# A change to a kernel

A Trainium2 kernel in raw Bass. Each change is traced through the code before it is run; then its result is given, and at the end why.

## The inputs

From the reference program:

~~~python
kernel_name = 'mk_decoder_postln_d1_seqx_r4_2cb7d6'
~~~

The reference program's inputs, by name, type and shape:

~~~text
x: float32 [2, 512, 512]
ctx_2048: float32 [2, 1024, 512]
L0_attn_wq_codes: float32 [512, 2048]
L0_attn_wq_scales: float32 [16, 2048]
L0_attn_bq: float32 [2048]
L0_attn_wk_codes: float32 [512, 2048]
L0_attn_wk_scales: float32 [16, 2048]
L0_attn_bk: float32 [2048]
L0_attn_wv_codes: float32 [512, 2048]
L0_attn_wv_scales: float32 [16, 2048]
L0_attn_bv: float32 [2048]
L0_attn_wo_codes: float32 [2048, 512]
L0_attn_wo_scales: float32 [64, 512]
L0_attn_bo: float32 [512]
L0_xattn_W_qkv: float32 [1536, 512]
L0_xattn_W_o: float32 [512, 512]
L0_xattn_beta_q: float32 []
L0_xattn_beta_k: float32 []
L0_xattn_gate: float32 []
L0_xattn_log_tau: float32 []
L0_ffn_w_gate_up: float32 [4096, 512]
L0_ffn_w_down: float32 [512, 2048]
~~~

## The kernel

This version passes the check below. Parts that the changes do not touch are left out, as marked.

~~~python
from contextlib import ExitStack
import concourse.bass as bass
from concourse import mybir
F32 = mybir.dt.float32
F32R = mybir.dt.float32r
BF16 = mybir.dt.bfloat16
ALU = mybir.AluOpType
ACT = mybir.ActivationFunctionType
AX = mybir.AxisListType.X
NB, S, D = 2, 512, 512
NH, HD = 16, 128
SC = float(HD) ** -0.5
NK = 1024
TOPK = 54
NM = 16
EPS = 1e-5
class Queue:
    def __init__(self, sem):
        self.sem = sem
        self.items = []
        self.n = 0
    def add(self, fn, waits, inc):
        if inc:
            self.n += 1
        self.items.append((waits, fn, inc))
        return (self.sem, self.n)
    def emit(self, eng):
        reached = {}
        for waits, fn, inc in self.items:
            for sem, v in waits:
                if reached.get(id(sem), 0) < v:
                    reached[id(sem)] = v
                    eng.wait_ge(sem, v)
            if fn is None:
                continue
            ins = fn(eng)
            if inc:
                ins.then_inc(self.sem, 1)
def flat(ws):
    out = []
    for w in ws:
        if w is None:
            continue
        if isinstance(w, list):
            out += flat(w)
        else:
            out.append(w)
    return out
def decoder_layer(nc, xT, xn, wq, sq, wk, sk, wv, sv, wo, so, bqk, bv, bo,
                  xwq, xwo, ctxT, ctxn, scal, wg, wu, wd, out):
    with ExitStack() as top:
        def sem(name):
            return top.enter_context(nc.semaphore(name))
        pe, act, dve, pool = (Queue(sem(n)) for n in ("s_pe", "s_act", "s_dve", "s_pool"))
        sp = Queue(None)
        def op(q, fn, *waits):
            return q.add(fn, flat(waits), True)
        class Slot:
            def __init__(self, name):
                self.sem = sem(name)
                self.n = 0
            def load(self, dst, src, *waits):
                self.n += 1
                s = self.sem
                sp.add(lambda e: e.dma_start(dst, src).then_inc(s, 16), flat(waits), False)
                return (s, 16 * self.n)
        def mm(outp, pairs, *waits, start=True, stop=True):
            ws = flat(waits)
            k = len(pairs)
            for i, (a, b) in enumerate(pairs):
                st, sp_ = start and i == 0, stop and i == k - 1
                last = i == k - 1
                def f(e, a=a, b=b, st=st, sp_=sp_):
                    return e.matmul(outp, a, b, start=st, stop=sp_)
                tok = pe.add(f, ws if i == 0 else [], last)
            return tok
        def three(ah, al, bh, bl):
            return [(al, bh), (ah, bh), (ah, bl)]
        P = [top.enter_context(nc.psum_tensor(f"p{i}", [128, 512], F32)) for i in range(8)]
        def sbt(ctx, name, shape, dt=F32):
            return ctx.enter_context(nc.sbuf_tensor(name, shape, dt))
        acc = sbt(top, "acc", [128, 8, 512])
        ident = sbt(top, "ident", [128, 128])
        bqk_t = sbt(top, "bqk_t", [128, 32])
        bv_t = sbt(top, "bv_t", [128, 16])
        nms = sbt(top, "nms", [128, 4])
        rs = sbt(top, "rs", [128, 4])
        ri = sbt(top, "ri", [128, 4])
        eps_t = sbt(top, "eps_t", [128, 1])
        sc_t = sbt(top, "sc_t", [128, 4])
        cf = sbt(top, "cf", [128, 8])
        st6 = sbt(top, "st6", [128, 8, 6])
        mv = sbt(top, "mv", [128, 8, 2])
        sd = sbt(top, "sd", [128, 8])
        rstd = sbt(top, "rstd", [128, 8])
        m8 = sbt(top, "m8", [128, 2, 8])
# ... lines 97 to 100 left out
        t_id = op(pool, lambda e: e.affine_select(
            out=ident[:, :], in_=ident[:, :], compare_op=ALU.not_equal, fill=1.0, base=0,
            pattern=[[-1, 128]], channel_multiplier=1), t_id0)
        t_eps = op(pool, lambda e: e.memset(eps_t[:, :], EPS))
        R1 = sbt(top, "R1", [128, 3 * 4096], F32R)
        WV = sbt(top, "WV", [128, 2, 4, 512], F32R)
        V = sbt(top, "V", [128, 2, 2, 4, 512], F32R)
        XT = R1[:, 0:8192].rearrange("p (b x k c) -> p b x k c", b=2, x=2, k=4)
        WQK = R1[:, 8192:12288].rearrange("p (s w x k c) -> p s w x k c", s=2, w=2, x=2, k=4)
        ph1 = ExitStack()
        WO = sbt(ph1, "WO", [128, 2, 2, 2, 512], F32R)
        QK = sbt(ph1, "QK", [128, 2, 2, 2, 512], F32R)
        OT = sbt(ph1, "OT", [128, 4, 2, 512], F32R)
        PT = sbt(ph1, "PT", [128, 2, 4, 512], F32R)
        PR = sbt(ph1, "PR", [128, 3, 512])
        RAW = sbt(ph1, "RAW", [128, 4, 512])
        SCL = sbt(ph1, "SCL", [128, 4, 512])
        JK = sbt(ph1, "JK", [128, 2, 512], BF16)
        raw_s = [Slot(f"s_raw{i}") for i in range(4)]
        scl_s = [Slot(f"s_scl{i}") for i in range(4)]
        misc_s = Slot("s_misc")
        acc_s = Slot("s_acc")
        t_b = misc_s.load(bqk_t[:, :], bqk)
        t_b = misc_s.load(bv_t[:, :], bv)
        t_b = misc_s.load(sc_t[:, :], scal)
        T_BIAS = t_b
        raw_free = [None] * 4
        npiece = [0]
        W = {}
        pend = []
        def piece_a(key, hi, lo, src, ssrc, sview, free, em, el):
            n = npiece[0]
            npiece[0] += 1
# ... lines 134 to 148 left out
            pend.append(b)
        def flush():
            while pend:
                pend.pop(0)()
        def prep_qk(j, w, em=None, el=None):
            h, s = j % 16, j % 2
            src, ss = ((wq, sq), (wk, sk))[w]
            hi = WQK[:, s, w, 0].rearrange("p a c -> p (a c)")
            lo = WQK[:, s, w, 1].rearrange("p a c -> p (a c)")
            piece_a(("qk", j, w), hi, lo, src[h], bc8(ss, h), 128, T.get(("proj", j - 2, w)),
                    em or pool, el or pool)
        def bc8(ss, h):
            return ss[:, h * 128:(h + 1) * 128].unsqueeze(1).to_broadcast((16, 8, 128))
        def prep_v(G, kt, em=None, el=None):
            g = G % 4
            ssrc = sv[:, g * 512:(g + 1) * 512].unsqueeze(1).to_broadcast((16, 8, 512))
            piece_a(("v", G), WV[:, 0, kt], WV[:, 1, kt], wv[g, kt], ssrc, 512,
                    T.get(("vproj", G - 1)), em or pool, el or dve)
# ... lines 167 to 171 left out
        T = {}
        bank = [None] * 8
        nf = [0]
        def fbank():
            k = nf[0] % 3
            nf[0] += 1
            return k, P[5 + k][:, :]
        evac = []
        def proj_qk(j, w):
            b, s = j // 16, j % 2
            k, ps = fbank()
            pairs = []
            for kt in range(4):
                pairs += three(WQK[:, s, w, 0, kt], WQK[:, s, w, 1, kt], XT[:, b, 0, kt], XT[:, b, 1, kt])
            t = mm(ps, pairs, W[("qk", j, w)], T[("xt", b)], bank[5 + k])
            T[("proj", j, w)] = t
            bias = bqk_t[:, w * 16 + j % 16:w * 16 + j % 16 + 1]
            hi, lo = QK[:, s, w, 0], QK[:, s, w, 1]
            free = T.get(("S", 4 * (j - 2) + 3))
            th = op(act, lambda e: e.activation(hi, ps, ACT.Identity, bias=bias), t, free, T_BIAS)
            def lo_():
                tl = op(dve, lambda e: e.scalar_tensor_tensor(
                    out=lo, in0=ps, scalar=bias, in1=hi, op0=ALU.add, op1=ALU.subtract), th, free, T_BIAS)
                bank[5 + k] = [th, tl]
                T[("qk", j, w)] = [th, tl]
            evac.append(lo_)
        def proj_v(G, tt):
            b = G // 4
            k, ps = fbank()
            pairs = []
            for kt in range(4):
                c = slice(tt * 128, (tt + 1) * 128)
                pairs += three(XT[:, b, 0, kt, c], XT[:, b, 1, kt, c], WV[:, 0, kt], WV[:, 1, kt])
            t = mm(ps, pairs, W[("v", G)], T[("xt", b)], bank[5 + k])
            if tt == 3:
                T[("vproj", G)] = t
            hi, lo = V[:, G % 2, 0, tt], V[:, G % 2, 1, tt]
            free = T.get(("AV", 4 * (G - 1) - 1))
            th = op(act, lambda e: e.activation(hi, ps, ACT.Copy), t, free)
            def lo_():
                tl = op(dve, lambda e: e.tensor_tensor(lo, ps, hi, ALU.subtract), th, free)
                bank[5 + k] = [th, tl]
                T.setdefault(("v", G), []).extend([th, tl])
            evac.append(lo_)
        def proj_o(p, tt):
            k, ps = fbank()
            pairs = []
# ... lines 219 to 228 left out
                ta = op(dve, lambda e: e.tensor_tensor(a, ps, a, ALU.add), t, T[("acc", r)])
# ... lines 230 to 232 left out
        def scores(i):
            j, qt = divmod(i, 4)
            s = j % 2
            c = slice(qt * 128, (qt + 1) * 128)
            ps = P[i % 2][:, :]
            T[("S", i)] = mm(ps, three(QK[:, s, 0, 0, c], QK[:, s, 0, 1, c], QK[:, s, 1, 0], QK[:, s, 1, 1]),
                             T[("qk", j, 0)], T[("qk", j, 1)], T.get(("exp", i - 2)))
            m = nms[:, i % 4:i % 4 + 1]
            tm = op(dve, lambda e: e.tensor_scalar(JK[:, i % 2, :], ps, -SC, None, ALU.mult, ALU.min, accum_out=m),
                    T[("S", i)], T.get(("max", i - 2)), T.get(("exp", i - 4)))
            T[("max", i)] = tm
        def softexp(i):
            ps = P[i % 2][:, :]
            m = nms[:, i % 4:i % 4 + 1]
            T[("exp", i)] = op(act, lambda e: e.activation(
                PR[:, i % 3, :], ps, ACT.Exp, bias=m, scale=SC, accum_out=rs[:, i % 4:i % 4 + 1]),
                T[("max", i)], T.get(("T", i - 3)), T.get(("rec", i - 4)), T_PR if i < 4 else None)
        def recip(i):
            T[("rec", i)] = op(dve, lambda e: e.reciprocal(ri[:, i % 4:i % 4 + 1], rs[:, i % 4:i % 4 + 1]),
                               T[("exp", i)], T.get(("norm", i - 4)))
        def norm(i):
            p = PR[:, i % 3, :]
            T[("norm", i)] = op(dve, lambda e: e.tensor_scalar(p, p, ri[:, i % 4:i % 4 + 1], None, ALU.mult),
                                T[("rec", i)])
        def transp(i):
            j, qt = divmod(i, 4)
            tp = P[2 + i % 2][:, :]
            free = T.get(("Tev", i - 2))
            for kt in range(4):
                c = slice(kt * 128, (kt + 1) * 128)
                t = pe.add(lambda e, c=c: e.transpose(tp[:, c], PR[:, i % 3, c], ident[:, :]),
                           flat([T[("norm", i)], free, t_id]) if kt == 0 else [], kt == 3)
            T[("T", i)] = t
            c = slice(qt * 128, (qt + 1) * 128)
            tv = tp.rearrange("p (a c) -> p a c", a=4)
            hi, lo = PT[:, 0, :, c], PT[:, 1, :, c]
            fr = T.get(("AV", j - 1))
            th = op(act, lambda e: e.activation(hi, tv, ACT.Copy), t, fr)
            def lo_():
                tl = op(dve, lambda e: e.tensor_tensor(lo, tv, hi, ALU.subtract), th, fr)
                T[("Tev", i)] = [th, tl]
            evac.append(lo_)
        def av(j):
            G, hh = j // 4, j % 4
            c = slice(hh * 128, (hh + 1) * 128)
            pairs = []
            for kt in range(4):
                pairs += three(V[:, G % 2, 0, kt, c], V[:, G % 2, 1, kt, c], PT[:, 0, kt], PT[:, 1, kt])
            ps = P[4][:, :]
            t = mm(ps, pairs, T[("v", G)], [T[("Tev", 4 * j + q)] for q in range(4)], T.get(("ot", j - 1)))
            T[("AV", j)] = t
            bias = bv_t[:, j % 16:j % 16 + 1]
            hi, lo = OT[:, j % 4, 0], OT[:, j % 4, 1]
            fr = T.get(("woproj", j // 2 - 2))
            th = op(act, lambda e: e.activation(hi, ps, ACT.Identity, bias=bias), t, fr, T_BIAS)
            def lo_():
                tl = op(dve, lambda e: e.scalar_tensor_tensor(
                    out=lo, in0=ps, scalar=bias, in1=hi, op0=ALU.add, op1=ALU.subtract), th, fr, T_BIAS)
                T[("ot", j)] = [th, tl]
            evac.append(lo_)
        def evacs():
            while evac:
                evac.pop(0)()
        def load_x(b):
            for kt in range(4):
                n = npiece[0]
                npiece[0] += 1
                k = n % 4
                td = raw_s[k].load(RAW[:, k, :], xT[b][:, kt * 512:(kt + 1) * 512], raw_free[k])
                raw, hi, lo = RAW[:, k, :], XT[:, b, 0, kt], XT[:, b, 1, kt]
                th = op(act, lambda e, raw=raw, hi=hi: e.activation(hi, raw, ACT.Copy), td)
                tl = op(dve, lambda e, raw=raw, hi=hi, lo=lo: e.tensor_tensor(lo, raw, hi, ALU.subtract), th)
                raw_free[k] = tl
                T.setdefault(("xt", b), []).extend([th, tl])
        def ln(r):
            a = acc[:, r]
            t1 = op(dve, lambda e: e.bn_stats(st6[:, r, :], a), T[("acc", r)])
            t2 = op(dve, lambda e: e.bn_aggr(mv[:, r, :], st6[:, r, :]), t1)
            return t2
        def ln_sqrt(b, ts):
            v = mv[:, 4 * b:4 * b + 4, 1]
            t = op(act, lambda e: e.activation(sd[:, 4 * b:4 * b + 4], v, ACT.Sqrt, bias=eps_t[:, 0:1]), ts, t_eps)
            return op(dve, lambda e: e.reciprocal(rstd[:, 4 * b:4 * b + 4], sd[:, 4 * b:4 * b + 4]), t)
        def ln_apply(r, t):
            a = acc[:, r]
            T[("acc", r)] = op(dve, lambda e: e.tensor_scalar(
                a, a, mv[:, r, 0:1], rstd[:, r:r + 1], ALU.subtract, ALU.mult), t)
        def to_T(r, dst, k, free):
            tp = P[k][:, :]
            for kt in range(4):
                c = slice(kt * 128, (kt + 1) * 128)
                t = pe.add(lambda e, c=c: e.transpose(tp[:, c], acc[:, r, c], ident[:, :]),
                           flat([T[("acc", r)], bank[k], t_id]) if kt == 0 else [], kt == 3)
            c = slice((r % 4) * 128, (r % 4 + 1) * 128)
            tv = tp.rearrange("p (a c) -> p a c", a=4)
            hi, lo = dst[:, 0, :, c], dst[:, 1, :, c]
            th = op(act, lambda e: e.activation(hi, tv, ACT.Copy), t, free)
            tl = op(dve, lambda e: e.tensor_tensor(lo, tv, hi, ALU.subtract), th, free)
            bank[k] = [th, tl]
            return [th, tl]
        def layer_norm(b):
            ts = [ln(4 * b + i) for i in range(4)]
            t = ln_sqrt(b, ts)
            for i in range(4):
                ln_apply(4 * b + i, t)
        def layer_norm_each(r):
            t = ln(r)
            v = mv[:, r, 1:2]
            t = op(act, lambda e: e.activation(sd[:, r:r + 1], v, ACT.Sqrt, bias=eps_t[:, 0:1]), t, t_eps)
            t = op(dve, lambda e: e.reciprocal(rstd[:, r:r + 1], sd[:, r:r + 1]), t)
            ln_apply(r, t)
        def piece_s(key, hi, lo, src, free, el=pool):
            n = npiece[0]
            npiece[0] += 1
            k = n % 4
            td = raw_s[k].load(RAW[:, k, :], src, raw_free[k])
            raw = RAW[:, k, :]
            th = op(act, lambda e: e.activation(hi, raw, ACT.Copy), td, free)
            def b():
                tl = op(el, lambda e: e.tensor_tensor(lo, raw, hi, ALU.subtract), th, free)
                raw_free[k] = tl
                T.setdefault(key, []).extend([th, tl])
            pend.append(b)
        XW = WV
        QX = V
        X2T = R1[:, 0:4096].rearrange("p (x k c) -> p x k c", x=2, k=4)
        CT = R1[:, 4096:12288].rearrange("p (k x c) -> p k x c", k=4, x=2)
        def q_proj_tile(b, m, k):
            ps = P[k][:, :]
            c = slice(m * 128, (m + 1) * 128)
            pairs = []
            for kt in range(4):
                pairs += three(XW[:, 0, kt, c], XW[:, 1, kt, c], X2T[:, 0, kt], X2T[:, 1, kt])
            t = mm(ps, pairs, T[("xw",)], T[("x2t", b)], bank[k])
            hi, lo = QX[:, b, 0, m], QX[:, b, 1, m]
            fr = T[("AV", 27 + 4 * b)]
            th = op(act, lambda e: e.activation(hi, ps, ACT.Copy), t, fr)
            tl = op(dve, lambda e: e.tensor_tensor(lo, ps, hi, ALU.subtract), th, fr)
            bank[k] = [th, tl]
            T.setdefault(("qx", b), []).extend([th, tl])
            T[("qlast", b)] = t
        NJ = 32
        load_x(0)
        prep_qk(0, 0, dve, dve)
        prep_qk(0, 1, pool, dve)
        flush()
        for kt in range(4):
            prep_v(0, kt, dve if kt % 2 else pool, dve)
            flush()
        t_acc = acc_s.load(acc[:, :, :], xn)
        t_bo = misc_s.load(PR[:, 2, :], bo.to_broadcast((128, 512)))
        for r in range(8):
            T[("acc", r)] = op(pool, lambda e, r=r: e.tensor_tensor(acc[:, r], acc[:, r], PR[:, 2, :], ALU.add),
                               t_acc, t_bo)
        T_PR = T[("acc", 7)]
        proj_qk(0, 0)
        proj_qk(0, 1)
        evacs()
        for tt in range(4):
            proj_v(0, tt)
            evacs()
        prep_qk(1, 0)
# ... lines 395 to 405 left out
        t2 = op(act, lambda e: e.activation(cf[:, 1:2], lt, ACT.Exp))
# ... lines 407 to 409 left out
        tb = op(dve, lambda e: e.tensor_scalar(cf[:, 5:6], cf[:, 3:4], bq_, None, ALU.mult), t)
        t = op(dve, lambda e: e.scalar_tensor_tensor(out=cf[:, 6:7], in0=cf[:, 4:5], scalar=bk_,
                                                     in1=cf[:, 5:6], op0=ALU.mult, op1=ALU.add), ta, tb)
        T_CF = op(dve, lambda e: e.tensor_scalar(cf[:, 7:8], cf[:, 6:7], cf[:, 1:2], float(D) ** -0.5,
                                                 ALU.mult, ALU.mult), t, t2)
        nct = [0]
        for i in range(4 * NJ):
# ... lines 417 to 420 left out
                proj_qk(j + 1, qt)
            if i + 1 < 4 * NJ:
                norm(i + 1)
            if qt == 0 and j > 0:
                av(j - 1)
            if qt >= 2 and j >= 2:
                proj_o(j // 2 - 1, 2 * (j % 2) + qt - 2)
# ... lines 428 to 430 left out
                    proj_v(g1, j % 4 - 1)
                if (j % 4, qt) == (3, 3):
                    proj_v(g1, 3)
            transp(i)
            if i + 2 < 4 * NJ:
                scores(i + 2)
            evacs()
# ... lines 438 to 448 left out
            for f in todo:
                f()
                while len(pend) > 1:
                    pend.pop(0)()
            if j == 10 and qt == 3:
                flush()
                load_x(1)
            if j == 18:
                if qt == 0:
                    t_ln = [ln(r) for r in range(4)]
                elif qt == 1:
                    t_ln = ln_sqrt(0, t_ln)
                else:
                    ln_apply(2 * qt - 4, t_ln)
                    ln_apply(2 * qt - 3, t_ln)
            if j == 19:
                k, _ = fbank()
                T.setdefault(("x2t", 0), []).extend(to_T(qt, X2T, 5 + k, None))
            if j == 29:
                piece_s(("xw",), XW[:, 0, qt], XW[:, 1, qt], xwq[:, qt], T[("vproj", 7)])
            if j == 31:
                k, _ = fbank()
                q_proj_tile(0, qt, 5 + k)
            if j >= 30 and j * 4 + qt >= 122:
                for u in range(2) if qt >= 2 or j == 31 else ():
                    n = nct[0]
                    if n < 8:
                        nct[0] += 1
                        kt, c = n // 2, slice((n % 2) * 512, (n % 2 + 1) * 512)
                        piece_s(("ct", 0), CT[:, kt, 0, c], CT[:, kt, 1, c], ctxT[0][:, kt, c],
                                T[("proj", 31, 1)])
                        while len(pend) > 1:
                            pend.pop(0)()
        flush()
        av(NJ - 1)
        evacs()
        for tt in range(4):
            proj_o(NJ // 2 - 1, tt)
            evacs()
        ph1.close()
        ends = [(q.sem, q.n) for q in (pe, act, dve, pool)]
        for q in (pe, act, dve, pool, sp):
            q.add(None, ends, False)
        ph2 = ExitStack()
        WF = sbt(ph2, "WF", [128, 4, 2, 512], F32R)
        CN = sbt(ph2, "CN", [128, 2, 2, 512], F32R)
        PX = sbt(ph2, "PX", [128, 2, 8, 512], F32R)
        SX = sbt(ph2, "SX", [128, 4, 1024])
        WX = sbt(ph2, "WX", [128, 2, 1024])
        RW = sbt(ph2, "RW", [128, 4, 512])
        SG = sbt(ph2, "SG", [128, 2, 512])
        OX = X2T
        WD = R1[:, 4096:7168].rearrange("p (s x c) -> p s x c", s=3, x=2)
        X3T = V[:, 0]
        HH = R1[:, 7168:9216].rearrange("p (s x c) -> p s x c", s=2, x=2)
# ... lines 504 to 506 left out
        nr = [0]
        def split(hi, lo, src, free, el=pool):
            k = nr[0] % 4
            nr[0] += 1
            td = rw_s[k].load(RW[:, k, :], src, rw_free[k])
            raw = RW[:, k, :]
            th = op(act, lambda e: e.activation(hi, raw, ACT.Copy), td, free)
            tl = op(el, lambda e: e.tensor_tensor(lo, raw, hi, ALU.subtract), th, free)
            rw_free[k] = tl
            return [th, tl]
        def load_ct(b, free):
            r = []
            for kt in range(4):
                for hf in range(2):
                    c = slice(hf * 512, (hf + 1) * 512)
                    r += split(CT[:, kt, 0, c], CT[:, kt, 1, c], ctxT[b][:, kt, c], free)
            T[("ct", b)] = r
        def xscores(b, qt):
            n = 4 * b + qt
            sl = n % 4
            tk = []
            for hf in range(2):
                k = 2 * (n % 2) + hf
                ps = P[k][:, :]
                c, cc = slice(qt * 128, (qt + 1) * 128), slice(hf * 512, (hf + 1) * 512)
                pairs = []
                for m in range(4):
                    pairs += three(QX[:, b, 0, m, c], QX[:, b, 1, m, c], CT[:, m, 0, cc], CT[:, m, 1, cc])
                t = mm(ps, pairs, T[("qx", b)], T[("ct", b)], bank[k])
                T[("sx", b)] = t
                o = SX[:, sl, cc]
                t = op(act, lambda e, o=o, ps=ps: e.activation(o, ps, ACT.Copy, scale=cf[:, 7:8]), t, T_CF,
                       T.get(("mask", n - 4)))
                bank[k] = t
                tk.append(t)
            T[("s", n)] = tk
        def topk(n):
            s = SX[:, n % 4, :]
            wk_ = WX[:, n % 2, :]
            src, t = s, T[("s", n)]
            tmr = tn = None
            m = m8[:, n % 2, :]
            for r in range(7):
                t = op(dve, lambda e, src=src: e.max(m, src), t, tmr, tn, T.get(("mask", n - 2)))
                if r == 0:
                    tn = op(dve, lambda e: e.tensor_scalar(nmx[:, n:n + 1], m[:, 0:1], -1.0, None, ALU.mult), t)
                yield
                if r < 6:
                    tmr = op(dve, lambda e, src=src: e.match_replace(wk_, m, src, -3.0e38), t,
                             T.get(("TX", n - 2)))
                    src = wk_
                    yield
            te = op(act, lambda e: e.activation(wk_, s, ACT.Exp, bias=nmx[:, n:n + 1]), t, tn)
            yield
            thr = m8[:, n % 2, 5:6]
            tk = op(dve, lambda e: e.scalar_tensor_tensor(out=wk_, in0=s, scalar=thr, in1=wk_, op0=ALU.is_ge,
                                                          op1=ALU.mult, accum_out=rsx[:, n:n + 1]), te)
            T[("mask", n)] = tk
            yield
            t = op(dve, lambda e: e.reciprocal(rix[:, n:n + 1], rsx[:, n:n + 1]), tk)
            T[("px", n)] = op(dve, lambda e: e.tensor_scalar(wk_, wk_, rix[:, n:n + 1], None, ALU.mult), t)
            yield
        def transx(n, ks):
            qt = n % 4
            c = slice(qt * 128, (qt + 1) * 128)
            for hf in range(2):
                k = ks[hf % len(ks)]
                tp = P[k][:, :]
                for a in range(4):
                    cs = slice(hf * 512 + a * 128, hf * 512 + (a + 1) * 128)
                    cd = slice(a * 128, (a + 1) * 128)
                    t = pe.add(lambda e, cs=cs, cd=cd, tp=tp: e.transpose(tp[:, cd], WX[:, n % 2, cs], ident[:, :]),
                               flat([T[("px", n)], bank[k]]) if a == 0 else [], a == 3)
                tv = tp.rearrange("p (a c) -> p a c", a=4)
                hi, lo = PX[:, 0, 4 * hf:4 * hf + 4, c], PX[:, 1, 4 * hf:4 * hf + 4, c]
                fr = T.get(("avx", n // 4 - 1))
                th = op(act, lambda e, hi=hi, tv=tv: e.activation(hi, tv, ACT.Copy), t, fr)
                tl = op(dve, lambda e, hi=hi, lo=lo, tv=tv: e.tensor_tensor(lo, tv, hi, ALU.subtract), th, fr)
                bank[k] = [th, tl]
                T.setdefault(("ptx", n // 4), []).extend([th, tl])
            T[("TX", n)] = t
        cn_free = [None] * 2
        def load_cn(b, kt):
            k = kt % 2
            T[("cn", b, kt)] = split(CN[:, k, 0], CN[:, k, 1], ctxn[b, kt], cn_free[k])
        def avx(b, w_o):
            for kt in range(8):
                for m in range(4):
                    c = slice(m * 128, (m + 1) * 128)
                    t = mm(P[m][:, :], three(CN[:, kt % 2, 0, c], CN[:, kt % 2, 1, c], PX[:, 0, kt], PX[:, 1, kt]),
                           T[("cn", b, kt)], T[("ptx", b)], bank[m] if kt == 0 else None,
                           start=kt == 0, stop=kt == 7)
                    if kt == 7:
                        T[("avm", m)] = t
                cn_free[kt % 2] = t
                if kt + 2 < 8:
                    load_cn(b, kt + 2)
            T[("avx", b)] = t
            ot = []
            for m in range(4):
                hi, lo, ps = OX[:, 0, m], OX[:, 1, m], P[m][:, :]
                fr = T.get(("ox_free",))
                th = op(act, lambda e, hi=hi, ps=ps: e.activation(hi, ps, ACT.Copy), T[("avm", m)], fr)
                tl = op(dve, lambda e, hi=hi, lo=lo, ps=ps: e.tensor_tensor(lo, ps, hi, ALU.subtract), th, fr)
                bank[m] = [th, tl]
                ot += [th, tl]
            for tt in range(4):
                r = 4 * b + tt
                k = 4 + tt % 4
                ps = P[k][:, :]
                c = slice(tt * 128, (tt + 1) * 128)
                pairs = []
                for m in range(4):
                    pairs += three(OX[:, 0, m, c], OX[:, 1, m, c], XW[:, 0, m], XW[:, 1, m])
                t = mm(ps, pairs, w_o, ot, bank[k])
                a = acc[:, r]
                ta = op(dve, lambda e, a=a, ps=ps: e.tensor_tensor(a, ps, a, ALU.add), t, T[("acc", r)])
                bank[k] = ta
                T[("acc", r)] = ta
            T[("ox_free",)] = t
        gu_free = [None] * 2
        wd_free = [None] * 3
        def load_gu(n):
            m, s = n % NM, n % 2
            T[("gu", n)] = [split(WF[:, 2 * s + i, 0], WF[:, 2 * s + i, 1], src, gu_free[s])
                            for i, src in enumerate((wg[m], wu[m]))]
        def load_wd(n):
            T[("wd", n)] = split(WD[:, n % 3, 0], WD[:, n % 3, 1], wd[n % NM], [wd_free[n % 3], T[("sx", 1)]])
        def ffn(b, weave):
            x3 = T[("x3", b)]
            def gu(n):
                m, s = n % NM, n % 2
                tg = []
                for i in range(2):
                    k = 4 + (2 * n + i) % 3
                    ps = P[k][:, :]
                    pairs = []
                    for kt in range(4):
                        c = slice(kt * 128, (kt + 1) * 128)
                        pairs += three(WF[:, 2 * s + i, 0, c], WF[:, 2 * s + i, 1, c], X3T[:, 0, kt], X3T[:, 1, kt])
                    tg.append((mm(ps, pairs, T[("gu", n)][i], x3, bank[k]), ps, k))
                (t0, g, kg), (t1, u, ku) = tg
                T[("x3_free",)] = gu_free[s] = t1
                hf = SG[:, s, :]
                ts = op(act, lambda e: e.activation(hf, g, ACT.Silu), t0, T.get(("hl", n - 2)))
                bank[kg] = ts
                th = op(dve, lambda e: e.tensor_tensor(hf, u, hf, ALU.mult), t1, ts)
                bank[ku] = th
                T[("hf", n)] = th
                fr = T.get(("down", n - 2))
                hi, lo = HH[:, s, 0, :], HH[:, s, 1, :]
                a = op(act, lambda e: e.activation(hi, hf, ACT.Copy), th, fr, T[("sx", 1)])
                c = op(dve, lambda e: e.tensor_tensor(lo, hf, hi, ALU.subtract), a, fr)
                T[("hl", n)] = [a, c]
            def down(n):
                m, s = n % NM, n % 2
                for tt in range(4):
                    c = slice(tt * 128, (tt + 1) * 128)
                    t = mm(P[tt][:, :], three(HH[:, s, 0, c], HH[:, s, 1, c], WD[:, n % 3, 0], WD[:, n % 3, 1]),
                           T[("hl", n)], T[("wd", n)], bank[tt] if m == 0 else None,
                           start=m == 0, stop=m == NM - 1)
                    if m == NM - 1:
                        T[("dn", tt)] = t
                T[("down", n)] = t
                wd_free[n % 3] = t
            for m in range(NM + 1):
                n = NM * b + m
                if m < NM:
                    gu(n)
                if m < NM and n + 2 < 2 * NM:
                    load_gu(n + 2)
                weave(m)
                if m > 0:
                    down(n - 1)
                    if n + 2 < 2 * NM:
                        load_wd(n + 2)
            for tt in range(4):
                r = 4 * b + tt
                a, ps = acc[:, r], P[tt][:, :]
                ta = op(dve, lambda e, a=a, ps=ps: e.tensor_tensor(a, ps, a, ALU.add), T[("dn", tt)], T[("acc", r)])
                bank[tt] = ta
                T[("acc", r)] = ta
        tb = [4, 5]
        def topk_all():
            g = [topk(n) for n in range(8)]
            for _ in range(13):
                next(g[0])
                yield
            for n in range(8):
                next(g[n])
                nx = g[n + 1] if n < 7 else None
                for _ in range(2):
                    if nx:
                        next(nx)
                        yield
                next(g[n])
                if nx:
                    next(nx)
                    yield
                next(g[n])
                transx(n, list(tb))
                yield
                if nx:
                    for _ in range(10):
                        next(nx)
                        yield
        gen = topk_all()
        def run(k):
            for _ in range(k):
                next(gen, None)
        xscores(0, 0)
        layer_norm(1)
        load_cn(0, 0)
        load_cn(0, 1)
        xscores(0, 1)
        run(2)
        T[("x2t", 1)] = []
        for i in range(4):
            T[("x2t", 1)] += to_T(4 + i, X2T, 6 + i % 2, T[("qlast", 0)])
            run(1)
        for m in range(4):
            q_proj_tile(1, m, 6 + m % 2)
            run(2)
        T[("ox_free",)] = T[("qlast", 1)]
        w_o = []
        for kt in range(4):
            w_o += split(XW[:, 0, kt], XW[:, 1, kt], xwo[:, kt], T[("qlast", 1)])
        xscores(0, 2)
        xscores(0, 3)
        load_ct(1, T[("sx", 0)])
        run(5)
        xscores(1, 0)
        run(16)
        xscores(1, 1)
        run(16)
        load_gu(0)
        load_gu(1)
        xscores(1, 2)
        while ("px", 3) not in T:
            run(1)
        avx(0, w_o)
        xscores(1, 3)
        load_wd(0)
        load_wd(1)
        load_wd(2)
        load_cn(1, 0)
        load_cn(1, 1)
        def x3(b):
            T[("x3", b)] = []
            for i in range(4):
                layer_norm_each(4 * b + i)
            for i in range(4):
                T[("x3", b)] += to_T(4 * b + i, X3T, 6 + i % 2, [T.get(("x3_free",)), T[("sx", 0)]])
        x3(0)
        tb[:] = [7]
        def weave(m):
            run(4)
        ffn(0, weave)
        run(1000)
        avx(1, w_o)
        x3(1)
        for i in range(4):
            layer_norm_each(i)
            out_s.load(out[i], acc[:, i], T[("acc", i)])
        ffn(1, lambda m: None)
        for i in range(4, 8):
            layer_norm_each(i)
# ... lines 774 to 778 left out
        def _(e):
            sp.emit(e)
        @block.tensor
        def _(e):
            pe.emit(e)
        @block.vector
        def _(e):
            dve.emit(e)
        @block.scalar
        def _(e):
            act.emit(e)
        @block.gpsimd
        def _(e):
            pool.emit(e)
def kernel(**inputs):
# ... lines 794 to 797 left out
    a = {k: np.asarray(v) for k, v in inputs.items()}
    def qk(w):
        return w.reshape(16, 4, 8, 16, 128).transpose(3, 0, 2, 1, 4).reshape(16, 128, 512)
    def rows(w):
        return w.reshape(4, 128, -1).transpose(1, 0, 2)
    x, ctx = a["x"], a["ctx_2048"]
    gu = a["L0_ffn_w_gate_up"]
    def inner(w):
        return w.reshape(16, 128, 4, 128).transpose(0, 3, 2, 1).reshape(16, 128, 512)
# ... lines 807 to 826 left out
    for name, v in arrays.items():
        v = np.ascontiguousarray(v)
        sent["in_" + name] = v
        args[name] = nc.dram_tensor("in_" + name, v.shape, mb.dt.from_np(v.dtype), kind="ExternalInput").ap()
    args["out"] = nc.dram_tensor("out_x", (8, 128, 512), mb.dt.float32, kind="ExternalOutput").ap()
# ... lines 832 to 835 left out
~~~

## The check

Each version is built for the chip and then run in the instruction-level simulator with its race detector on. The run must end, and the outputs must be finite and agree with the reference within bounds. A version can fail by a data race, a semaphore race, a deadlock, NaN or inf, wrong values, a read of memory that it has not written, or a refusal by the build. The simulator fills memory that was never written with NaN and refuses most reads of bytes that still belong to an earlier tile.

## Change 1, to the kernel above

~~~diff
--- before.py
+++ after.py
@@ -64,7 +64,7 @@
                 s = self.sem
                 sp.add(lambda e: e.dma_start(dst, src).then_inc(s, 16), flat(waits), False)
                 return (s, 16 * self.n)
-        def mm(outp, pairs, *waits, start=True, stop=True):
+        def mm(outp, pairs, *waits, start=True, stop=True, at={}):
             ws = flat(waits)
             k = len(pairs)
             for i, (a, b) in enumerate(pairs):
@@ -72,7 +72,7 @@
                 last = i == k - 1
                 def f(e, a=a, b=b, st=st, sp_=sp_):
                     return e.matmul(outp, a, b, start=st, stop=sp_)
-                tok = pe.add(f, ws if i == 0 else [], last)
+                tok = pe.add(f, (ws if i == 0 else []) + flat(at.get(i, [])), last)
             return tok
         def three(ah, al, bh, bl):
             return [(al, bh), (ah, bh), (ah, bl)]
@@ -86,6 +86,7 @@
         nms = sbt(top, "nms", [128, 4])
         rs = sbt(top, "rs", [128, 4])
         ri = sbt(top, "ri", [128, 4])
+        dm = sbt(top, "dm", [128, 1])
         eps_t = sbt(top, "eps_t", [128, 1])
         sc_t = sbt(top, "sc_t", [128, 4])
         cf = sbt(top, "cf", [128, 8])
@@ -115,6 +116,7 @@
         PR = sbt(ph1, "PR", [128, 3, 512])
         RAW = sbt(ph1, "RAW", [128, 4, 512])
         SCL = sbt(ph1, "SCL", [128, 4, 512])
+        BO = sbt(ph1, "BO", [128, 512])
         JK = sbt(ph1, "JK", [128, 2, 512], BF16)
         raw_s = [Slot(f"s_raw{i}") for i in range(4)]
         scl_s = [Slot(f"s_scl{i}") for i in range(4)]
@@ -183,7 +185,8 @@
             pairs = []
             for kt in range(4):
                 pairs += three(WQK[:, s, w, 0, kt], WQK[:, s, w, 1, kt], XT[:, b, 0, kt], XT[:, b, 1, kt])
-            t = mm(ps, pairs, W[("qk", j, w)], T[("xt", b)], bank[5 + k])
+            xt = T[("xt", b)]
+            t = mm(ps, pairs, W[("qk", j, w)], bank[5 + k], at={3 * a: xt[2 * a:2 * a + 2] for a in range(4)})
             T[("proj", j, w)] = t
             bias = bqk_t[:, w * 16 + j % 16:w * 16 + j % 16 + 1]
             hi, lo = QK[:, s, w, 0], QK[:, s, w, 1]
@@ -202,7 +205,8 @@
             for kt in range(4):
                 c = slice(tt * 128, (tt + 1) * 128)
                 pairs += three(XT[:, b, 0, kt, c], XT[:, b, 1, kt, c], WV[:, 0, kt], WV[:, 1, kt])
-            t = mm(ps, pairs, W[("v", G)], T[("xt", b)], bank[5 + k])
+            wv_ = W[("v", G)]
+            t = mm(ps, pairs, T[("xt", b)], bank[5 + k], at={3 * a: wv_[2 * a:2 * a + 2] for a in range(4)})
             if tt == 3:
                 T[("vproj", G)] = t
             hi, lo = V[:, G % 2, 0, tt], V[:, G % 2, 1, tt]
@@ -246,7 +250,7 @@
             m = nms[:, i % 4:i % 4 + 1]
             T[("exp", i)] = op(act, lambda e: e.activation(
                 PR[:, i % 3, :], ps, ACT.Exp, bias=m, scale=SC, accum_out=rs[:, i % 4:i % 4 + 1]),
-                T[("max", i)], T.get(("T", i - 3)), T.get(("rec", i - 4)), T_PR if i < 4 else None)
+                T[("max", i)], T.get(("T", i - 3)), T.get(("rec", i - 4)))
         def recip(i):
             T[("rec", i)] = op(dve, lambda e: e.reciprocal(ri[:, i % 4:i % 4 + 1], rs[:, i % 4:i % 4 + 1]),
                                T[("exp", i)], T.get(("norm", i - 4)))
@@ -307,8 +311,15 @@
         def ln(r):
             a = acc[:, r]
             t1 = op(dve, lambda e: e.bn_stats(st6[:, r, :], a), T[("acc", r)])
-            t2 = op(dve, lambda e: e.bn_aggr(mv[:, r, :], st6[:, r, :]), t1)
-            return t2
+            return op(dve, lambda e: e.bn_aggr(mv[:, r, :], st6[:, r, :]), t1)
+        def ln_stats(r, st):
+            last = st.pop("last", None)
+            if r is not None:
+                a = acc[:, r]
+                st["last"] = (r, op(dve, lambda e: e.bn_stats(st6[:, r, :], a), T[("acc", r)]))
+            if last:
+                q, tq = last
+                st.setdefault("t", []).append(op(dve, lambda e: e.bn_aggr(mv[:, q, :], st6[:, q, :]), tq))
         def ln_sqrt(b, ts):
             v = mv[:, 4 * b:4 * b + 4, 1]
             t = op(act, lambda e: e.activation(sd[:, 4 * b:4 * b + 4], v, ACT.Sqrt, bias=eps_t[:, 0:1]), ts, t_eps)
@@ -317,7 +328,7 @@
             a = acc[:, r]
             T[("acc", r)] = op(dve, lambda e: e.tensor_scalar(
                 a, a, mv[:, r, 0:1], rstd[:, r:r + 1], ALU.subtract, ALU.mult), t)
-        def to_T(r, dst, k, free):
+        def to_T(r, dst, k, free, into):
             tp = P[k][:, :]
             for kt in range(4):
                 c = slice(kt * 128, (kt + 1) * 128)
@@ -327,14 +338,11 @@
             tv = tp.rearrange("p (a c) -> p a c", a=4)
             hi, lo = dst[:, 0, :, c], dst[:, 1, :, c]
             th = op(act, lambda e: e.activation(hi, tv, ACT.Copy), t, free)
-            tl = op(dve, lambda e: e.tensor_tensor(lo, tv, hi, ALU.subtract), th, free)
-            bank[k] = [th, tl]
-            return [th, tl]
-        def layer_norm(b):
-            ts = [ln(4 * b + i) for i in range(4)]
-            t = ln_sqrt(b, ts)
-            for i in range(4):
-                ln_apply(4 * b + i, t)
+            def lo_():
+                tl = op(dve, lambda e: e.tensor_tensor(lo, tv, hi, ALU.subtract), th, free)
+                bank[k] = [th, tl]
+                into.extend([th, tl])
+            return lo_
         def layer_norm_each(r):
             t = ln(r)
             v = mv[:, r, 1:2]
@@ -372,19 +380,18 @@
             T.setdefault(("qx", b), []).extend([th, tl])
             T[("qlast", b)] = t
         NJ = 32
+        prep_qk(0, 0, pool, dve)
+        flush()
         load_x(0)
-        prep_qk(0, 0, dve, dve)
         prep_qk(0, 1, pool, dve)
         flush()
         for kt in range(4):
             prep_v(0, kt, dve if kt % 2 else pool, dve)
             flush()
         t_acc = acc_s.load(acc[:, :, :], xn)
-        t_bo = misc_s.load(PR[:, 2, :], bo.to_broadcast((128, 512)))
-        for r in range(8):
-            T[("acc", r)] = op(pool, lambda e, r=r: e.tensor_tensor(acc[:, r], acc[:, r], PR[:, 2, :], ALU.add),
-                               t_acc, t_bo)
-        T_PR = T[("acc", 7)]
+        t_bo = misc_s.load(BO[:, :], bo.to_broadcast((128, 512)))
+        def add_bo(r):
+            T[("acc", r)] = op(pool, lambda e: e.tensor_tensor(acc[:, r], acc[:, r], BO[:, :], ALU.add), t_acc, t_bo)
         proj_qk(0, 0)
         proj_qk(0, 1)
         evacs()
@@ -421,6 +428,8 @@
                 proj_qk(j + 1, qt)
             if i + 1 < 4 * NJ:
                 norm(i + 1)
+            if qt == 3:
+                transp(i)
             if qt == 0 and j > 0:
                 av(j - 1)
             if qt >= 2 and j >= 2:
@@ -431,7 +440,8 @@
                     proj_v(g1, j % 4 - 1)
                 if (j % 4, qt) == (3, 3):
                     proj_v(g1, 3)
-            transp(i)
+            if qt < 3:
+                transp(i)
             if i + 2 < 4 * NJ:
                 scores(i + 2)
             evacs()
@@ -453,6 +463,8 @@
             if j == 10 and qt == 3:
                 flush()
                 load_x(1)
+            if j in (1, 5):
+                add_bo(j - 1 + qt)
             if j == 18:
                 if qt == 0:
                     t_ln = [ln(r) for r in range(4)]
@@ -463,7 +475,7 @@
                     ln_apply(2 * qt - 3, t_ln)
             if j == 19:
                 k, _ = fbank()
-                T.setdefault(("x2t", 0), []).extend(to_T(qt, X2T, 5 + k, None))
+                to_T(qt, X2T, 5 + k, None, T.setdefault(("x2t", 0), []))()
             if j == 29:
                 piece_s(("xw",), XW[:, 0, qt], XW[:, 1, qt], xwq[:, qt], T[("vproj", 7)])
             if j == 31:
@@ -482,9 +494,12 @@
         flush()
         av(NJ - 1)
         evacs()
+        st = {}
         for tt in range(4):
             proj_o(NJ // 2 - 1, tt)
             evacs()
+            ln_stats(4 + tt, st)
+        ln_stats(None, st)
         ph1.close()
         ends = [(q.sem, q.n) for q in (pe, act, dve, pool)]
         for q in (pe, act, dve, pool, sp):
@@ -523,6 +538,9 @@
             T[("ct", b)] = r
         def xscores(b, qt):
             n = 4 * b + qt
+            if ("s", n) in T:
+                return
+            assert n < 4 or ("mask", n - 4) in T
             sl = n % 4
             tk = []
             for hf in range(2):
@@ -566,30 +584,30 @@
             t = op(dve, lambda e: e.reciprocal(rix[:, n:n + 1], rsx[:, n:n + 1]), tk)
             T[("px", n)] = op(dve, lambda e: e.tensor_scalar(wk_, wk_, rix[:, n:n + 1], None, ALU.mult), t)
             yield
-        def transx(n, ks):
+        def transx(n, hf, k):
             qt = n % 4
             c = slice(qt * 128, (qt + 1) * 128)
-            for hf in range(2):
-                k = ks[hf % len(ks)]
-                tp = P[k][:, :]
-                for a in range(4):
-                    cs = slice(hf * 512 + a * 128, hf * 512 + (a + 1) * 128)
-                    cd = slice(a * 128, (a + 1) * 128)
-                    t = pe.add(lambda e, cs=cs, cd=cd, tp=tp: e.transpose(tp[:, cd], WX[:, n % 2, cs], ident[:, :]),
-                               flat([T[("px", n)], bank[k]]) if a == 0 else [], a == 3)
-                tv = tp.rearrange("p (a c) -> p a c", a=4)
-                hi, lo = PX[:, 0, 4 * hf:4 * hf + 4, c], PX[:, 1, 4 * hf:4 * hf + 4, c]
-                fr = T.get(("avx", n // 4 - 1))
-                th = op(act, lambda e, hi=hi, tv=tv: e.activation(hi, tv, ACT.Copy), t, fr)
-                tl = op(dve, lambda e, hi=hi, lo=lo, tv=tv: e.tensor_tensor(lo, tv, hi, ALU.subtract), th, fr)
+            tp = P[k][:, :]
+            for a in range(4):
+                cs = slice(hf * 512 + a * 128, hf * 512 + (a + 1) * 128)
+                cd = slice(a * 128, (a + 1) * 128)
+                t = pe.add(lambda e, cs=cs, cd=cd: e.transpose(tp[:, cd], WX[:, n % 2, cs], ident[:, :]),
+                           flat([T[("px", n)], bank[k]]) if a == 0 else [], a == 3)
+            tv = tp.rearrange("p (a c) -> p a c", a=4)
+            hi, lo = PX[:, 0, 4 * hf:4 * hf + 4, c], PX[:, 1, 4 * hf:4 * hf + 4, c]
+            fr = T.get(("avx", n // 4 - 1))
+            th = op(act, lambda e: e.activation(hi, tv, ACT.Copy), t, fr)
+            T[("TX", n)] = t
+            def lo_():
+                tl = op(dve, lambda e: e.tensor_tensor(lo, tv, hi, ALU.subtract), th, fr)
                 bank[k] = [th, tl]
                 T.setdefault(("ptx", n // 4), []).extend([th, tl])
-            T[("TX", n)] = t
+            return lo_
         cn_free = [None] * 2
         def load_cn(b, kt):
             k = kt % 2
             T[("cn", b, kt)] = split(CN[:, k, 0], CN[:, k, 1], ctxn[b, kt], cn_free[k])
-        def avx(b, w_o):
+        def avx(b, w_o, between):
             for kt in range(8):
                 for m in range(4):
                     c = slice(m * 128, (m + 1) * 128)
@@ -610,6 +628,10 @@
                 tl = op(dve, lambda e, hi=hi, lo=lo, ps=ps: e.tensor_tensor(lo, ps, hi, ALU.subtract), th, fr)
                 bank[m] = [th, tl]
                 ot += [th, tl]
+            op(act, lambda e: e.activation(dm[:, 0:1], eps_t[:, 0:1], ACT.Sqrt), t_eps, T.get(("dm",)))
+            T[("dm",)] = (act.sem, act.n)
+            between()
+            st = {}
             for tt in range(4):
                 r = 4 * b + tt
                 k = 4 + tt % 4
@@ -623,7 +645,21 @@
                 ta = op(dve, lambda e, a=a, ps=ps: e.tensor_tensor(a, ps, a, ALU.add), t, T[("acc", r)])
                 bank[k] = ta
                 T[("acc", r)] = ta
+                ln_stats(r, st)
             T[("ox_free",)] = t
+            ln_stats(None, st)
+            tn = ln_sqrt(b, st["t"])
+            T[("x3", b)] = []
+            los = []
+            for i in range(4):
+                ln_apply(4 * b + i, tn)
+                los.append(to_T(4 * b + i, X3T, 4 + i, [T.get(("x3_free",)), T[("sx", 0)]], T[("x3", b)]))
+                if i == 2:
+                    los.pop(0)()
+            for f in los:
+                f()
+            op(act, lambda e: e.activation(dm[:, 0:1], eps_t[:, 0:1], ACT.Silu), t_eps, T[("dm",)])
+            T[("dm",)] = (act.sem, act.n)
         gu_free = [None] * 2
         wd_free = [None] * 3
         def load_gu(n):
@@ -687,43 +723,54 @@
                 bank[tt] = ta
                 T[("acc", r)] = ta
         tb = [4, 5]
+        def stream(first):
+            for n in range(first, 8, 2):
+                if ("s", n) not in T:
+                    xscores(n // 4, n % 4)
+                yield from topk(n)
+                lo0 = transx(n, 0, tb[0])
+                yield
+                if len(tb) > 1:
+                    lo1 = transx(n, 1, tb[1])
+                    lo0()
+                else:
+                    lo0()
+                    yield
+                    yield
+                    lo1 = transx(n, 1, tb[0])
+                yield
+                lo1()
         def topk_all():
-            g = [topk(n) for n in range(8)]
-            for _ in range(13):
-                next(g[0])
+            ab = [stream(0), stream(1)]
+            for _ in range(3):
+                next(ab[0])
                 yield
-            for n in range(8):
-                next(g[n])
-                nx = g[n + 1] if n < 7 else None
-                for _ in range(2):
-                    if nx:
-                        next(nx)
+            while ab:
+                for g in list(ab)[::-1]:
+                    try:
+                        next(g)
                         yield
-                next(g[n])
-                if nx:
-                    next(nx)
-                    yield
-                next(g[n])
-                transx(n, list(tb))
-                yield
-                if nx:
-                    for _ in range(10):
-                        next(nx)
-                        yield
+                    except StopIteration:
+                        ab.remove(g)
         gen = topk_all()
         def run(k):
             for _ in range(k):
                 next(gen, None)
+        def until(*key):
+            while key not in T:
+                next(gen)
         xscores(0, 0)
-        layer_norm(1)
+        tn = ln_sqrt(1, st["t"])
+        for r in range(4, 8):
+            ln_apply(r, tn)
         load_cn(0, 0)
         load_cn(0, 1)
+        T[("x2t", 1)] = []
+        los = [to_T(4 + i, X2T, 4 + i, T[("qlast", 0)], T[("x2t", 1)]) for i in range(4)]
+        for f in los:
+            f()
         xscores(0, 1)
-        run(2)
-        T[("x2t", 1)] = []
-        for i in range(4):
-            T[("x2t", 1)] += to_T(4 + i, X2T, 6 + i % 2, T[("qlast", 0)])
-            run(1)
+        run(5)
         for m in range(4):
             q_proj_tile(1, m, 6 + m % 2)
             run(2)
@@ -734,37 +781,26 @@
         xscores(0, 2)
         xscores(0, 3)
         load_ct(1, T[("sx", 0)])
-        run(5)
+        until("mask", 0)
         xscores(1, 0)
-        run(16)
+        until("mask", 1)
         xscores(1, 1)
-        run(16)
         load_gu(0)
         load_gu(1)
+        until("mask", 2)
         xscores(1, 2)
-        while ("px", 3) not in T:
+        while len(T.get(("ptx", 0), [])) < 16:
             run(1)
-        avx(0, w_o)
-        xscores(1, 3)
+        avx(0, w_o, lambda: xscores(1, 3))
         load_wd(0)
         load_wd(1)
         load_wd(2)
         load_cn(1, 0)
         load_cn(1, 1)
-        def x3(b):
-            T[("x3", b)] = []
-            for i in range(4):
-                layer_norm_each(4 * b + i)
-            for i in range(4):
-                T[("x3", b)] += to_T(4 * b + i, X3T, 6 + i % 2, [T.get(("x3_free",)), T[("sx", 0)]])
-        x3(0)
         tb[:] = [7]
-        def weave(m):
-            run(4)
-        ffn(0, weave)
+        ffn(0, lambda m: run(4))
         run(1000)
-        avx(1, w_o)
-        x3(1)
+        avx(1, w_o, lambda: None)
         for i in range(4):
             layer_norm_each(i)
             out_s.load(out[i], acc[:, i], T[("acc", i)])
~~~

### Trace

1. Hunks in order.
- `mm` gains `at`, extra waits before pair i.
- `dm` [128,1] and `BO` [128,512] are allocated.
- `proj_qk` and `proj_v` spread the xt and wv tokens by kt.
- `softexp` loses `T_PR`.
- `ln_stats` is added. `to_T` returns a deferred `lo_` that sets `bank[k]`.
- Start-up puts `prep_qk(0, 0)` before `load_x(0)`. The bo load goes to BO, and the adds become `add_bo(r)` at j 1 and 5.
- `transp(i)` is earlier at qt 3. Statistics of rows 4..7 join the last `proj_o`.
- `xscores` gets a guard and an assert. `transx` does one half per call and defers its low part.
- `avx` takes `between` and does the norm, `to_T` into banks 4..7, and dummy activations on `dm`.
- `topk_all` becomes two interleaved `stream` generators; the driver uses `until`; `tb` is still [4, 5], then [7].

2. `at`: does token 2a belong to kt a? `load_x` extends `[th, tl]` per kt, and three pairs per kt make pair 3a the first of kt a. For x this matches. The W lists are filled in `piece_a`, partly left out; nothing printed contradicts eight tokens in kt order. PE matmuls start and complete in order.

3. BO and `T_PR`: bo no longer lies in PR, so `softexp` needs no wait for it. `add_bo` waits `t_acc, t_bo`. j=1 gives r = 0..3, j=5 gives r = 4..7. The first `proj_o` is at j=2, qt=2, and rows 4..7 are first due at j=18, so the keys exist. The Pool reads of BO end before `ends` passes, so phase 2 may reuse the bytes.

4. Space. Large top tensors: 16384 + 49152 + 16384 + 32768 = 114688. Phase 1: 65536 + 6144 + 8192 + 8192 + 2048, plus BO 2048 = 92160. Phase 2: 16384 + 8192 + 32768 + 16384 + 8192 + 8192 + 4096 = 94208. Phase 2 stays the peak at 208896, and printed small tensors bring about 1.2 KiB more. The peak grows by `dm` alone, 4 bytes plus padding, against about 208 KiB usable per the Trainium skill's SBUF page. It fits.

5. Start-up slots: pieces are n=0 qk, 1..4 x, 5 qk, 6..9 v. n=4 reuses RAW slot 0 and waits `raw_free[0]`, which the preceding `flush()` has set if `piece_a` sets it as `piece_s` does (partly left out). The x tokens chain onward.

6. `transp` at qt 3: it needs norm(i), issued one iteration before, `Tev(i-2)` and `AV(j-1)`, all present. Its `lo_` still runs in the same `evacs()`. No bank token is skipped.

7. `ln_stats`: r=4 stores last; r=5 issues stats 5 and aggr 4; the None call issues aggr 7. Four tokens reach `ln_sqrt(1, st["t"])`. In `avx`, `mv` rows are rewritten after DVE has already waited for the earlier Sqrt through `reciprocal`. `dm` activations wait on the previous `dm` token. Both closed.

8. Can a queue deadlock? Every token waited on comes from an op appended earlier, in all queues, so program order is a valid schedule.

9. `stream` step count. `topk` yields 7 + 6 + 3 = 16 times. Step 17 does `lo0 = transx(n, 0, tb[0])`. With two banks, step 18 does the second `transx` and `lo0()`, and the next step runs `lo1()` together with step 1 of n+2: a cycle of 18. The lead is `for _ in range(3)`; then each round runs s1 first, s0 second, so in round k s1 is at step k and s0 at k+3. Bank 4: s0 step 17 in round 14, its low part in round 15, s1's `transx` in round 17. Bank 5: s0 in round 15, low part in round 16, s1 in round 18. With [4, 5] the bank list is always fresh.

10. Where do the streams stand at `tb[:] = [7]`? The loop ends when `ptx 0` has 16 entries: s1's `lo1()` for n=3, at s1 step 37, which is local step 1 of n=5. s0 is then at step 39, local step 3 of n=4. The assert for n=7 holds, mask 3 existing. With r the local round, s1 is at local r and s0 at local r+3, s1 first.

11. One-bank mode: local 17 `transx` half 0; 18 `lo0()`; 19 an empty yield; 20 `transx` half 1; 21 `lo1()`. Can both streams hold bank 7 at once?
- r=14: s0 does transx(4,0,7).
- r=15: s0's `lo0()` sets `bank[7] = [th, tl]` of (4,0).
- r=17: s1, local 17, does transx(5,0,7), waiting on those tokens. Its `lo_` is pending, so `bank[7]` is unchanged.
- r=17: s0, local 20, does transx(4,1,7). Its wait is `flat([T[("px", n)], bank[k]])` with the same old tokens of (4,0).
- r=18: s1 runs `lo0()`; only now would `bank[7]` name the (5,0) readers.

12. Does something else order them? Counting from the first weave step (s0, r=1), s1 at r=17 is step 32, the last of `weave(7)`; s0 at r=17 is step 33, the first of `weave(8)`. Between them PE gets down(6) and gu(8). down(6) waits hl(6) and wd(6), both older. gu(8) waits weights loaded at m=6, x3, and banks 5 and 6 last set by gu(6) and gu(7). px(4) was issued at r=13. None of these reaches the ACT copy of (5,0), nor its DVE subtraction, which is issued after step 33. So PE transposes (4,1) into P[7] with no order against ACT and DVE reading (5,0) there.

13. The Trainium skill's PSUM page calls a TensorE write with another engine's access to one bank and quadrant a collision. Here the bytes also coincide, and the subtraction may read (4,1)'s data.

14. Weighing: the missing edge is in the program itself, hence on every schedule, in the middle of ffn(0). No earlier build refusal, unwritten read or hang was found. Wrong PX low parts could follow, but the unordered bank 7 access is met first. The forecast is a data race.

Verdict before the run: it fails with a data race (chance of passing: 4 in 100).

### Result

The version failed with a data race.

~~~text
PsumBankConflict: PSUM bank conflict (core 0): PE WRITE(p7) and the earlier Activation READ(p7) both use PSUM bank 7, partitions 0-31, and nothing orders them: the earlier instruction is Activation instruction #662 and engine PE is only synchronized with Activation instructions through #659.
Prior Instruction I-9838 : ACT Activation wait:S[s_pe]>=570 out=[dt.float32r@PX_set+128:[[8192, 128], [512, 4], [1, 128]]] in=[dt.float32@p7_set:[[512, 128], [1, 512]], 0, 1, 0] func=ActivationFunctionType.Copy  update:S[s_act]++1
Current Instruction I-5147 :  PE Matmult out=[dt.float32@p7_set:[[512, 128], [1, 128]]] in=[dt.float32@ident_set:[[128, 128], [1, 128]], dt.float32@WX_set+512:[[2048, 128], [1, 128]]] start_tensor_calc=True stop_tensor_calc=True is_transpose=True tile_size=(128, 128) tile_position=(0, 0) 
~~~

## Trying a fix

Steps 11 and 12 found this fault. Activation #662 writes `PX_set+128` from p7: half 0 of n=5. The current PE instruction reads `WX_set+512`: half 1 of n=4, also into p7. PE knows Activation only through #659, since `bank[7]` is stale while `lo_` is pending.

~~~diff
--- before.py
+++ after.py
@@ -585,5 +585,8 @@
             T[("px", n)] = op(dve, lambda e: e.tensor_scalar(wk_, wk_, rix[:, n:n + 1], None, ALU.mult), t)
             yield
+        held = set()
         def transx(n, hf, k):
+            assert k not in held
+            held.add(k)
             qt = n % 4
             c = slice(qt * 128, (qt + 1) * 128)
@@ -602,4 +605,5 @@
                 tl = op(dve, lambda e: e.tensor_tensor(lo, tv, hi, ALU.subtract), th, fr)
                 bank[k] = [th, tl]
+                held.discard(k)
                 T.setdefault(("ptx", n // 4), []).extend([th, tl])
             return lo_
@@ -729,4 +733,6 @@
                     xscores(n // 4, n % 4)
                 yield from topk(n)
+                while tb[0] in held:
+                    yield
                 lo0 = transx(n, 0, tb[0])
                 yield
@@ -738,4 +744,6 @@
                     yield
                     yield
+                    while tb[0] in held:
+                        yield
                     lo1 = transx(n, 1, tb[0])
                 yield
~~~

Half 1 of n=4 moves from round 17 to 18, after `lo0()` of n=5 has refreshed `bank[7]`; half 1 of n=5 then follows in round 20, after the low part of round 19. A holder always releases at its next step, so neither loop can stall, and `run(1000)` absorbs the extra yield. No space is added. The two-bank rounds never meet, so the assert should stay silent. What remains is a fault later in `ffn(0)` or `avx(1)` that this one hid. Chance of passing: 87 in 100.

The patched version passed the check.

The run confirms the order on bank 7 and a silent `assert k not in held`; nothing was run on a chip. The patch cures the fault: the later transpose is issued once `lo_` has refreshed `bank[k]`. It gives up the overlapping turn: a `stream` that finds the bank held spends a generator step on an empty `yield`. `to_T` defers `bank[k]` too, but its callers use distinct banks or run `lo_` at once. The start-up, BO and `dm` hunks were not tested alone.

## Why change 1 failed

Unless another wait orders the writer after those readers, a bank's tokens must name its latest readers before the next writer's wait is built from them, because `flat([T[("px", n)], bank[k]])` is evaluated when the transpose is appended. The original `transx` set `bank[k]` right after issuing both reads, which protected these lines.

A chip would be exposed too (not run). The Trainium skill's PSUM page says a TensorE write at the same time as a ScalarE read in one bank and quadrant raises `PSUM_COLLISION` and mostly returns wrong data to the reader.

The trace in hindsight. The forecast was right. Steps 11 and 12 decided it, and their counts hold: generator steps 32 and 33, the last of `weave(7)` and the first of `weave(8)`, with only down(6) and gu(8) between them on PE. The cycles of step 9, the positions of step 10 and the byte sums of step 4 recount correctly. Steps 2, 3 and 5 lean on left-out lines of `piece_a` and `proj_o`. The result settles that the build accepts the kernel. The patched version keeps the start-up reorder, the BO move and the `dm` activations as the change wrote them, and it passes with them.

To carry over. When the update of a buffer's release token is deferred, step by hand through all the code that can append a writer of that buffer in the meantime, such as a second interleaved generator. Check that no new writer takes the token while an older reader's update is still pending, unless another wait already orders that writer after the reader.
